# A change to a kernel

A Trainium2 kernel in Tile. Each change is traced through the code before it is run; then its result is given, and at the end why.

## The inputs

From the reference program:

~~~python
kernel_name = 'mk_adaln_ffn_d1_seqx_r4_c95fc1'
~~~

The reference program's inputs, by name, type and shape:

~~~text
x: float32 [32, 64, 1024]
itok_B_8_3872: int32 [32]
L0_cond_log_dt: float32 [64]
L0_cond_C: float32 [64, 64, 2]
L0_cond_log_A_real: float32 [64, 64]
L0_cond_A_imag: float32 [64, 64]
L0_cond_D: float32 [64]
L0_ffn_gate_qweight: int32 [128, 2752]
L0_ffn_gate_scales: float16 [8, 2752]
L0_ffn_gate_zeros: int32 [8, 344]
L0_ffn_up_qweight: int32 [128, 2752]
L0_ffn_up_scales: float16 [8, 2752]
L0_ffn_up_zeros: int32 [8, 344]
L0_ffn_down_qweight: int32 [344, 1024]
L0_ffn_down_scales: float16 [22, 1024]
L0_ffn_down_zeros: int32 [22, 128]
~~~

## The kernel

This version passes the check below. Parts that the changes do not touch are left out, as marked.

~~~python
from contextlib import ExitStack, nullcontext
import numpy as np
import concourse.bass as bass
import concourse.tile as tile
from concourse import mybir
from concourse._compat import with_exitstack
F32 = mybir.dt.float32
F16 = mybir.dt.float16
F8 = mybir.dt.float8e4
# ... lines 10 to 15 stand in the diff
PSUM = bass.MemoryType.PSUM
DRAM = bass.MemoryType.DRAM
B, H, L, N = 32, 64, 1024, 64
# ... lines 19 to 31 stand in the diff
LN2_LO = -2.12194440e-4
TWO_PI = 6.283185307179586
EXPM1 = (0.00139338, 0.00836325, 0.04166646, 0.16666577, 0.5, 1.0)
def split_bits(v, *bits):
    parts = []
    for b in bits:
        e = np.floor(np.log2(abs(v)))
        q = 2.0 ** (e - b + 1)
        p = np.floor(v / q) * q
        parts.append(float(p))
        v -= p
    return parts + [float(np.float32(v))]
C1, C2, C3 = split_bits(TWO_PI, 8, 8)
NCONST = 108
def shape_constants():
    c = np.zeros((128, NCONST), np.float32)
    c[:, 0:32] = np.arange(32)
    c[:, 32:64] = 32 * np.arange(32)
# ... lines 50 to 55 stand in the diff
def head_coefficients(nc, side, co, temp, prm, sgn, h0, nh):
    t = lambda n=1: temp([128, n, nh], F32) if n > 1 else temp([128, nh], F32)
    ts, tt, stt = nc.vector.tensor_scalar, nc.vector.tensor_tensor, nc.vector.scalar_tensor_tensor
    gt, gs = side.tensor_tensor, side.tensor_scalar
    hs = slice(h0, h0 + nh)
    wide = lambda a: a.unsqueeze(1).to_broadcast([128, 2, nh])
    def expm1_parts(x):
        n = x.shape[1] if len(x.shape) == 3 else 1
        k, r, q, p2 = t(n), t(n), t(n), t(n)
        ts(k, x, LOG2E, MAGIC, ALU.mult, ALU.add)
        ts(k, k, -MAGIC, None, ALU.add)
        stt(r, k, -LN2_HI, x, ALU.mult, ALU.add)
        stt(r, k, -LN2_LO, r, ALU.mult, ALU.add)
        ts(p2.bitcast(I32), k, 127.0, 8388608.0, ALU.add, ALU.mult)
        ts(q, r, EXPM1[0], None, ALU.mult)
        for c in EXPM1[1:]:
            stt(q, q, c, r, ALU.add, ALU.mult)
        return q, p2
    ex = t(2)
    ts(ex, prm[:, 0:2, hs], -87.0, 88.0, ALU.max, ALU.min)
    q, p2 = expm1_parts(ex)
    stt(ex, q, 1.0, p2, ALU.add, ALU.mult)
# ... lines 78 to 81 left out
    stt(na, ea, -1.0, dt, ALU.mult, ALU.mult)
    tt(w, aim, dt, ALU.mult)
    yield
    ts(wh, w, 1.0 / TWO_PI, MAGIC / 8192.0, ALU.mult, ALU.add)
    ts(wh, wh, -MAGIC / 8192.0, None, ALU.add)
    stt(wl, wh, -C1, w, ALU.mult, ALU.add)
# ... lines 88 to 104 left out
    nc.scalar.activation(sh, fr, AF.Sin, scale=3.1415925)
    nc.scalar.activation(sn, fr, AF.Sin, scale=6.283185)
# ... lines 107 to 135 left out
def decay_tables_wide(nc, pool, co, cst, h0, nh):
# ... lines 137 to 143 left out
    yield [xd[:, h:h + 8] for h in range(0, nh, 8)]
def phase_tables(nc, side, pool, co, cst, h0, nh):
    ts, tt, stt = nc.vector.tensor_scalar, nc.vector.tensor_tensor, nc.vector.scalar_tensor_tensor
    hs = slice(h0, h0 + nh)
    idx = cst[:, 0:64].unsqueeze(1).to_broadcast([128, nh, 64])
    per = lambda a, n: a[:, hs].unsqueeze(2).to_broadcast([128, nh, n])
    t = lambda name, n: pool.tile([128, nh, n], F32, name=name)
    off1, off2 = cst[:, 64:65], cst[:, 65:66]
    ph, pl = t("ph", 64), t("pl", 64)
    tt(ph, per(co["wh"], 64), idx, ALU.mult)
    side.tensor_tensor(pl, per(co["wl"], 64), idx, ALU.mult)
    r1, r2 = t("r1", 64), t("r2", 32)
    ts(r1, ph, off1, MAGIC, ALU.add, ALU.add)
    ts(r2, ph[:, :, 32:], off2, MAGIC, ALU.add, ALU.add)
    stt(r1, r1, MAGIC, ph, ALU.subtract, ALU.subtract)
    stt(r2, r2, MAGIC, ph[:, :, 32:], ALU.subtract, ALU.subtract)
    stt(r1, r1, off1, pl, ALU.subtract, ALU.subtract)
    stt(r2, r2, off2, pl[:, :, 32:], ALU.subtract, ALU.subtract)
    for r in (r1, r2):
        nc.scalar.activation(r, r, AF.Sin, scale=3.1415925)
    for r in (r1, r2):
        sq_op = nc.scalar.activation(r, r, AF.Square, scale=1.4142135623730951)
    return r1, r2, sq_op
def kernel_factors(nc, pool, co, xd, s1, s2, h0, nh):
    tt, stt = nc.vector.tensor_tensor, nc.vector.scalar_tensor_tensor
    per = lambda a: a[:, h0:h0 + nh].unsqueeze(2).to_broadcast([128, nh, 32])
    t = lambda name: pool.tile([128, 8, 32], F32, name=name, bufs=2)[:, :nh, :]
    e1, e2 = t("e1t"), t("e2t")
    stt(e2, s1[:, :, :32], 1.0, xd[:, :, :32], ALU.subtract, ALU.mult)
    stt(e1, s1[:, :, 32:], 1.0, per(co["ab"][:, 0]), ALU.subtract, ALU.mult)
    stt(s2, s2, 1.0, per(co["ab"][:, 1]), ALU.subtract, ALU.mult)
# ... lines 175 to 180 stand in the diff
    def tile(self, shape, dtype, name):
        return self.take(shape, dtype, name)
class Core:
    def __init__(self, ctx, tc, io):
        self.tc, self.nc, self.io = tc, tc.nc, io
        pool = lambda name, **k: ctx.enter_context(tc.tile_pool(name=name, **k))
        self.keep = pool("keep", bufs=1)
# ... lines 188 to 212 stand in the diff
            self.ps[place] = self.ps_stack[place].enter_context(self.tc.tile_pool(
                name=f"ps_{place}_{mode}", bufs=PLACES[place, mode], space=PSUM,
                side="left" if place == "a" else "right"))
            self.ps_mode[place] = mode
    def need(self, *keys):
        while not self.ready.issuperset(keys):
            next(self.unpacking)
    def psum(self, name, place="a"):
        shape = [128, 2 if self.ps_mode[place] == "pair" else 1, 512]
        return self.ps[place].tile(shape, F32, name=name, tag=place)
    def pool_first(self, out, a, b, op):
        with self.tc.high_priority(offset=300):
            self.nc.gpsimd.tensor_tensor(out, a, b, op)
    def dve(self, ns):
        self.lag = max(-LAG_LIMIT, min(LAG_LIMIT, self.lag + ns))
    def act(self, ns):
        self.lag = max(-LAG_LIMIT, min(LAG_LIMIT, self.lag - ns))
    def scratch(self, tiles):
        spaces = [[t.rearrange("p g t -> p (g t)") if len(t.shape) == 3 else t.rearrange("p g k t -> p (g k t)"), 0]
                  for t in tiles]
        def take(shape, dt, name=None):
            n = 1
            for d in shape[1:]:
                n *= d
            size = n * SIZE[dt] // 2
            for sp in spaces:
                if sp[1] + size <= sp[0].shape[1]:
                    v = sp[0][:shape[0], sp[1]:sp[1] + size].bitcast(dt)
                    sp[1] += size
                    if len(shape) == 3:
                        v = v.rearrange("p (a b) -> p a b", b=shape[2])
                    return v
            raise ValueError(name)
        return take
    def after(self, key):
        return self.tc.issue_after(self.marks[key]) if key in self.marks else nullcontext()
    def mark(self, key, inst):
        self.marks[key] = inst.ins
    def load_params(self, take):
        nc, io = self.nc, self.io
        self.prm = take([128, 5, H], F32)
        nc.sync.dma_start(self.prm, io["prm"])
        self.cst = self.keep.tile([128, NCONST], F32, name="cst")
        nc.sync.dma_start(self.cst, io["cst"])
    def load_small(self):
        nc, io, take = self.nc, self.io, self.take
        self.lens = take([128, B], I32)
        nc.sync.dma_start(self.lens, io["lens"])
        self.sgu = take([128, NT, GH], F16)
# ... lines 262 to 267 stand in the diff
        nc.vector.tensor_copy(lf, self.lens)
        self.mask = self.keep.tile([128, 8, B], F32, name="mask")
        nc.vector.tensor_tensor(
            self.mask,
            self.cst[:, 68:76].unsqueeze(2).to_broadcast([128, 8, B]),
            lf.unsqueeze(1).to_broadcast([128, 8, B]),
            ALU.is_lt,
        )
        nc.vector.tensor_scalar(self.mask, self.mask, 1.0 / KSCALE, None, ALU.mult)
    def scale_ratios(self, s16, nt, g, name, last_factor):
        nc, keep = self.nc, self.keep
        ratio = keep.tile([128, nt, g - 1], F32, name=name + "r")
        last = keep.tile([128, nt], F32, name=name + "l")
        s, z = self.take([128, nt, g], F32), self.take([128, nt, g], F32)
        nc.scalar.copy(s, s16)
        for t0, t1, p0, p1, f in last_factor:
            nc.scalar.mul(last[p0:p1, t0:t1], s[p0:p1, t0:t1, g - 1], f)
        nc.vector.tensor_scalar(z, s, 0.0, 2.0 ** -60, ALU.is_equal, ALU.mult)
        nc.vector.tensor_tensor(s, s, z, ALU.add)
        for t0 in range(0, nt, 11):
            t1 = min(nt, t0 + 11)
            nc.vector.reciprocal(z[:, t0:t1], s[:, t0:t1])
        nc.vector.tensor_tensor(ratio, s[:, :, : g - 1], z[:, :, 1:], ALU.mult)
# ... lines 291 to 297 stand in the diff
                             skip_group_check=True)
        kb = pool.tile([32, 2, 8, 32], F16, name="kb", bufs=2)[:, :, :nh, :]
        nc.scalar.activation(kb[:, 0], q, AF.Copy, scale=KSCALE)
        nc.vector.scalar_tensor_tensor(kb[:, 1], q, KSCALE, kb[:, 0], ALU.mult, ALU.subtract)
        for k in range(2):
            (nc.scalar if h0 < 8 else nc.sync).dma_start(
                self.kpad[h0:h0 + nh, k, 128:].rearrange("h (a b) -> a h b", b=32), kb[:, k])
        self.known.update(range(h0, h0 + nh))
    def taps(self, pool, h0):
        if h0 // 16 not in self.dm:
            dm = pool.tile([1, 16, 32], F32, name="dm") if h0 >= 32 else self.take([1, 16, 32], F32)
            self.nc.sync.dma_start(dm, self.io["dpad"][:, h0:h0 + 16, :])
            self.dm[h0 // 16] = dm
    def group(self, pool, h0, nh, xd, tables=None):
        nc, co = self.nc, self.co
        side = nc.vector
        self.taps(pool, h0)
        with self.after("dve" if h0 >= 32 else ("y", 15)):
            s1, s2, sq_op = phase_tables(nc, side, tables or pool, co, self.cst, h0, nh)
        self.mark(("sq", h0), sq_op)
        self.dve(3900)
        self.act(3000)
        yield
        with self.after("dve" if h0 >= 32 else None):
            e1, e2, last = kernel_factors(nc, pool, co, xd[:, h0 % 8:h0 % 8 + nh], s1, s2, h0, nh)
        self.mark(("e", h0), last)
        self.dve(2100)
        self.factors = e1, e2
        yield
        self.make_kernel(pool, e1, e2, h0, nh)
        yield
    def groups(self, pool, tables, starts):
        steps = decay_tables_wide(self.nc, tables, self.co, self.cst, starts[0], 8 * len(starts))
        next(steps)
        for _ in range(4):
            yield
        with self.after("act"):
            xds = next(steps)
        self.act(2000 * len(xds))
        yield
        for h0, xd in zip(starts, xds):
            yield from self.group(pool, h0, 8, xd)
    def conv_fetch(self, k):
        self.raw[k] = [self.take([128, 32 * B], d) for d in (F32, F16, F16)]
        self.us[k] = [r.rearrange("p (c h b) -> p c h b", h=4, b=B) for r in self.raw[k]]
        self.nc.sync.dma_start(self.raw[k][0], self.io["xF"][k])
    def conv_split(self, k, after):
        u, uh, ul = self.us[k]
        with self.after(("sq", after)):
            self.nc.scalar.copy(uh, u)
        with self.after(("e", after)):
            self.nc.vector.tensor_tensor(ul, u, uh, ALU.subtract)
        self.us[k] = uh, ul
    def conv_load(self, h0):
        nc = self.nc
        u = self.cv.tile([128, 8, 4, B], F32, name="u", bufs=1)
        nc.sync.dma_start(u.rearrange("p c h b -> p (c h b)"), self.io["xF"][h0 // 4])
        uh = self.cv.tile([128, 8, 4, B], F16, name="uh")
        ul = self.cv.tile([128, 8, 4, B], F16, name="ul")
        nc.scalar.copy(uh, u)
        self.act(1000)
        nc.vector.tensor_tensor(ul, u, uh, ALU.subtract)
        self.dve(1200)
        return uh, ul
    def toeplitz(self, h):
# ... lines 363 to 369 stand in the diff
            t0 = self.cv.tile([128, 2, L], F16, name="t0", bufs=3)
        self.nc.sync.dma_start(
            t0, bass.AP(self.kpad.tensor, self.kpad.offset + h * 2304 + 1, ap=[[1, 128], [1152, 2], [1, L]])
        )
        return t0
    def conv_head(self, hh):
        nc = self.nc
        h = hh % 16
        for k in range(hh, hh + 4):
            if k // 4 not in self.us and k // 16 == hh // 16:
                self.us[k // 4] = self.conv_load(4 * (k // 4))
        for k in range(hh, hh + (16 if hh < 16 else 3)):
            if k not in self.t0 and k // 16 == hh // 16 and k in self.known:
                self.t0[k] = self.toeplitz(k)
# ... lines 384 to 390 stand in the diff
                nc.tensor.matmul(
                    q[:, d:, h % 2, :], t0[:, lw, 128 * d:128 * d + 128], uu[:, 0:8 - d, h % 4, :],
                    start=(d == 0 and k == 0 and h % 2 == 0), stop=(d == 7 and k == 2 and h % 2 == 1),
                    skip_group_check=True,
                )
            yield
        if h % 2 == 1:
            ts = slice(32 * (h - 1), 32 * (h + 1))
            y = self.cv.tile([128, 8, 2, B], F32, name="y", bufs=2)
# ... lines 400 to 407 stand in the diff
            self.dve(660)
            self.act(570)
# ... lines 410 to 465 stand in the diff
            self.mark("dve", self.nc.vector.tensor_scalar(q, q, col, None, ALU.mult))
        else:
            self.act(220 + 370 * n)
            self.mark("act", self.nc.scalar.activation(q, q, AF.Copy, scale=col))
    def products(self, i, b, v):
        nc = self.nc
        if b == 0:
            hl = self.ihl[:, i]
        else:
            hl = self.fw.tile([128, 2, 512], F16, name="spill", bufs=1)
        nc.scalar.copy(hl[:, 0], v)
        self.act(520)
# ... lines 478 to 514 stand in the diff
            if g < GH - 1:
                self.rescale(q, self.rgu[:, ct, g:g + 1], 2)
                yield
        last = self.lgu[:, ct:ct + 1]
        if ct < 21:
            sg = self.fw.tile([128, 2, 512], F32, name="sg", tag="sg", bufs=2)
            nc.scalar.activation(sg, q, AF.Silu, scale=last)
            self.act(1000)
            self.sg[ct] = sg
        elif ct < 42:
            v = self.fw.tile([128, 2, 512], F32, name="v", bufs=1)
            nc.vector.scalar_tensor_tensor(v, q, last, self.sg.pop(ct - 21), ALU.mult, ALU.mult)
            self.dve(1200)
            for b in range(2):
                self.products(ct - 21, b, v[:, b])
        else:
            sg = self.fw.tile([128, 2, 512], F32, name="sg", tag="sg", bufs=2)
            v = self.fw.tile([128, 2, 512], F32, name="v", bufs=1)
            lo, hi = slice(0, 64), slice(64, 128)
            nc.scalar.activation(sg[hi], q[lo], AF.Silu, scale=last[lo])
            nc.vector.scalar_tensor_tensor(v[hi], q[hi], last[hi], sg[hi], ALU.mult, ALU.mult)
            for b, ic in enumerate(self.ic):
# ... lines 537 to 571 stand in the diff
        xr = pool([128, 2, 512], F32) if callable(pool) else pool.tile([128, 2, 512], F32, name="xr", tag="sg", bufs=2)
# ... lines 573 to 606 stand in the diff
                active.remove(a)
# ... lines 608 to 617 stand in the diff
                while credit[side] >= 1:
                    credit[side] -= 1
                    next(side, None)
@with_exitstack
def tile_ssm_ffn(ctx, tc, io):
    nc = tc.nc
    c = Core(ctx, tc, io)
    keep = c.keep
    def drain(gens):
        for u, ahead in zip(gens, gens[2:] + [None, None]):
            for n, _ in enumerate(u):
# ... lines 629 to 636 stand in the diff
    kg = kg_stack.enter_context(tc.tile_pool(name="kg", bufs=1))
    take = c.scratch(c.x[1])
    c.load_params(take)
    zero = take([H, 2, 128], F16)
    nc.gpsimd.memset(zero, 0.0)
    warm = take([128, 1], F32)
    nc.vector.memset(warm, 0.0)
    nc.scalar.activation(warm, warm, AF.Exp)
    co = c.co = {k: keep.tile([128, H], F32, name=k) for k in ("wh", "wl", "na")}
    co["ab"] = keep.tile([128, 2, H], F32, name="ab")
# ... lines 647 to 652 stand in the diff
    nc.sync.dma_start(c.kpad[:, :, 0:128], zero)
    next(unpacks[0])
    next(unpacks[1])
    for k in range(2, 4):
        c.conv_fetch(k)
    c.taps(kg, 16)
    xd = [decay_tables(nc, kg, co, c.cst, h0) for h0 in (0, 8)]
    next(steps)
    next(steps)
    tables = ScratchPool(take)
# ... lines 663 to 669 stand in the diff
            pass
        for h in range(h0, h0 + 4):
            c.t0[h] = c.toeplitz(h)
        busy(8 - 4 * k)
        c.conv_split(k, h0)
    next(g8)
    next(g8)
    c.masks()
    with c.after(("sq", 8)):
        xd += [decay_tables(nc, kg, co, c.cst, h0) for h0 in (16, 24)]
    tc.no_sync_barrier()
    g16, g24 = (c.group(kg, h0, 8, xd[h0 // 8]) for h0 in (16, 24))
    def ratios_gu():
        c.rgu, c.lgu = c.scale_ratios(c.sgu, NT, GH, "gu", [
            (0, 21, 0, 128, 1.0), (21, 42, 0, 128, 0.0625), (42, 43, 0, 64, 1.0), (42, 43, 64, 128, 0.0625)])
    def ratios_dn():
        c.rdn, c.ldn = c.scale_ratios(c.sdn, GH, GI, "dn", [(0, 8, 0, 128, 16.0)])
    def kernel_8():
        next(g8)
        for k in (2, 3):
            c.conv_split(k, 8)
# ... lines 691 to 698 stand in the diff
    next(g24)
    def second():
        next(g24)
        c.us[4] = c.conv_load(16)
        for _ in range(6):
            yield
        next(g16)
        for h in range(16, 19):
            c.t0[h] = c.toeplitz(h)
        for _ in range(14):
            yield
# ... lines 710 to 716 stand in the diff
    def slowly(gen):
        for _ in gen:
# ... lines 719 to 725 stand in the diff
            c.prm = take([128, 5, H], F32)
            nc.sync.dma_start(c.prm, io["prm"])
            yield from slowly(head_coefficients(nc, nc.vector, co, take, c.prm, c.cst[:, 66:67], 32, 32))
            yield from slowly(c.groups(kg2, ScratchPool(take), (32, 40, 48, 56)))
        for blk in (2, 3):
            yield from c.conv(blk)
    def residuals():
        take = c.scratch(c.x[0])
        c.res = [c.residual(take, n0, 3) for n0 in (0, 2, 4, 6)]
        yield
    late_it = late()
    sides = {
        0: [(unpack_it, RATES["first"][0], False), (second(), RATES["first"][1], True)],
        1: [(unpack_it, RATES["second"], False)],
        2: [(unpack_it, RATES["pairs"], False)],
        3: [(late_it, RATES["late"], False)],
# ... lines 742 to 758 stand in the diff
    A = np.asarray
    xt = A(x).transpose(2, 1, 0)
    C = A(L0_cond_C)
    log_dt = np.broadcast_to(A(L0_cond_log_dt)[None, :], (N, H))
    prm = np.stack([A(L0_cond_log_A_real).T, log_dt, A(L0_cond_A_imag).T, C[:, :, 0].T, C[:, :, 1].T], 1)
    dpad = np.zeros((1, H, 32), np.float32)
# ... lines 765 to 771 stand in the diff
        "prm": np.concatenate([prm, prm], 0),
        "cst": shape_constants(),
        "dpad": dpad,
# ... lines 775 to 784 stand in the diff
    import concourse.bacc as bacc
    from concourse.bass_utils import run_bass_kernel_spmd
    arrays = layout(**inputs)
    nc = bacc.Bacc("TRN2", target_bir_lowering=False, num_devices=1)
    io = {k: nc.dram_tensor(k, v.shape, mybir.dt.from_np(v.dtype), kind="ExternalInput").ap()
          for k, v in arrays.items()}
    io["out"] = nc.dram_tensor("out", (L, H * B), F32, kind="ExternalOutput").ap()
    with tile.TileContext(nc) as tc:
        tile_ssm_ffn(tc, io)
    r = run_bass_kernel_spmd(nc, [arrays], core_ids=[0])
    out = r.results[0]["out"].reshape(L, H, B)
    return np.ascontiguousarray(out.transpose(2, 1, 0))
~~~

## The check

Each version is built for the chip and then run in the instruction-level simulator with its race detector on. The run must end, and the outputs must be finite and agree with the reference within bounds. A version can fail by a data race, a semaphore race, a deadlock, NaN or inf, wrong values, a read of memory that it has not written, or a refusal by the build. The simulator fills memory that was never written with NaN and refuses most reads of bytes that still belong to an earlier tile. Tile gives a tile its slot at its first write; tiles of one tag take their slots in the order in which the code first writes them, while other ready work may be reordered; a deadlock over slots is found when the kernel is built.

## Change 1, to the kernel above

~~~diff
--- before.py
+++ after.py
@@ -10,6 +10,7 @@
 I32 = mybir.dt.int32
 I8 = mybir.dt.int8
 U8 = mybir.dt.uint8
+U16 = mybir.dt.uint16
 AF = mybir.ActivationFunctionType
 ALU = mybir.AluOpType
 SIZE = {F32: 4, I32: 4, F16: 2}
@@ -19,13 +20,12 @@
 INTER = 2752
 GH, GI = 8, 22
 NT = 43
-GU_CHUNKS = [(0, 512), (512, 512), (1024, 512), (1536, 512), (2048, 512), (2560, 192)]
+NI = 21
+PIECE, DPIECE, ZBYTES = 2048, 2816, 66560
 KSCALE = 64.0
-PLACES = {("a", "pair"): 1, ("a", "single"): 2, ("b", "pair"): 3, ("b", "single"): 6}
+PLACES = {("a", "pair"): 1, ("a", "single"): 2, ("b", "pair"): 3}
 MAGIC = 12582912.0
-LOW_NIBBLES = 0x0F0F0F0F
-UNPACK_SPLIT_NS, UNPACK_NIBBLE_NS = 900, 600
-RATES = {"first": (0.06, 2.6), "second": 0.14, "pairs": 0.25, "late": 1.35}
+RATES = {"first": (0.1, 5.2), "second": 0.5, "pairs": 0.45, "late": 2.4}
 LAG_LIMIT = 6000.0
 LOG2E = 1.4426950408889634
 LN2_HI = 0.693359375
@@ -50,6 +50,7 @@
     c[:64, 64], c[64:, 64] = 0.0, -0.25
     c[:64, 65], c[64:, 65] = -0.25, 0.0
     c[:64, 66], c[64:, 66] = 2.0, -2.0
+    c[:, 67] = np.array([0, 4] * 64, np.int32).view(np.float32)
     c[:, 76] = 1.0
     c[:, 68:76] = np.arange(128)[:, None] + 128 * np.arange(8)[None, :]
     return c
@@ -175,6 +176,15 @@
     tt(e1, e1, s2, ALU.add)
     last = tt(e1, e1, xd[:, :, 32:], ALU.mult)
     return e1, e2, last
+class Later:
+    def __init__(self, make, *args):
+        self.make, self.args, self.gen = make, args, None
+    def __iter__(self):
+        return self
+    def __next__(self):
+        if self.gen is None:
+            self.gen = self.make(*self.args)
+        return next(self.gen)
 class ScratchPool:
     def __init__(self, take):
         self.take = take
@@ -188,25 +198,26 @@
         self.cv = pool("cv", bufs=2)
         self.fw = pool("fw", bufs=2)
         self.up_stack = ctx.enter_context(ExitStack())
-        self.up = self.up_stack.enter_context(tc.tile_pool(name="up", bufs=2, side="right"))
+        self.up = self.up_stack.enter_context(tc.tile_pool(name="up", bufs=3, side="right"))
         self.dram = pool("dram", bufs=1, space=DRAM)
         self.ps, self.ps_stack, self.ps_mode = {}, {}, {}
         for place in "ba":
             self.ps_stack[place] = ctx.enter_context(ExitStack())
-            self.banks(place, "single")
+            self.banks(place, "single" if place == "a" else "pair")
         self.lag = 0.0
         self.kpad = self.dram.tile([H, 2, 1152], F16, name="kpad")
         self.dm, self.known, self.ready = {}, set(), set()
         self.marks = {}
         self.sg, self.t0, self.us, self.raw = {}, {}, {}, {}
+        self.passed, self.loaded = {}, {}
         keep = self.keep
-        self.wgu = [[keep.tile([128, GH, min(w, 2688 - w0)], F8, name=f"w{which}{w0}") for w0, w in GU_CHUNKS]
-                    for which in range(2)]
+        self.w = keep.tile([128, NI, 2, GH, 128], F8, name="w")
         self.wmix = keep.tile([128, GH, 128], F8, name="wmix")
         self.x = [[keep.tile([128, 8, 512], F16, name=f"x{k}{b}") for k in "hl"] for b in range(2)]
         self.ihl = keep.tile([128, 21, 2, 512], F16, name="ihl")
         self.ic = [keep.tile([128, 512], F16, name=f"ic{b}") for b in range(2)]
         self.spill = self.dram.tile([21, 128, 2, 512], F16, name="spill")
+        self.zc = self.dram.tile([128, ZBYTES // 128], U8, name="zc")
     def banks(self, place, mode):
         if self.ps_mode.get(place) != mode:
             self.ps_stack[place].close()
@@ -262,6 +273,18 @@
         nc.sync.dma_start(self.sgu, io["sgu"])
         self.sdn = take([128, GH, GI], F16)
         nc.sync.dma_start(self.sdn, io["sdn"])
+    def zero_points(self, take):
+        nc = self.nc
+        ts, stt = nc.vector.tensor_scalar, nc.vector.scalar_tensor_tensor
+        raw = take([128, ZBYTES // 512], I32)
+        nc.sync.dma_start(raw, self.io["zeros"])
+        t = take([128, ZBYTES // 512], I32)
+        lanes, out = raw.bitcast(U16), t.bitcast(U16)
+        ts(out, lanes, 4, 0x0F00, ALU.logical_shift_right, ALU.bitwise_and)
+        ts(lanes, lanes, 0x000F, None, ALU.bitwise_and)
+        nc.vector.tensor_tensor(out, out, lanes, ALU.bitwise_or)
+        ts(out, out, 0x3F3F, None, ALU.bitwise_xor)
+        nc.sync.dma_start(self.zc, t.bitcast(U8))
     def masks(self):
         nc = self.nc
         lf = self.take([128, B], F32)
@@ -291,7 +314,7 @@
         return ratio, last
     def make_kernel(self, pool, e1, e2, h0, nh):
         nc = self.nc
-        q = self.psum("kq")[:32, 0, :32 * nh].rearrange("p (h n) -> p h n", n=32)
+        q = self.psum("kq", "b" if h0 < 16 else "a")[:32, 0, :32 * nh].rearrange("p (h n) -> p h n", n=32)
         nc.tensor.matmul(q, self.cst[0:1, 76:108], self.dm[h0 // 16][:, h0 % 16:h0 % 16 + nh], start=True, stop=False, skip_group_check=True)
         for h in range(nh):
             nc.tensor.matmul(q[:, h, :], e1[:, h, :], e2[:, h, :], start=False, stop=(h == nh - 1),
@@ -363,7 +386,7 @@
         halves = lambda t: t.rearrange("p (k l) -> p k l", k=2)
         if h < 8 or h == 15:
             j = h % 15
-            t0 = halves(self.wgu[j % 2][1 + j // 2].rearrange("p g w -> p (g w)").bitcast(F16))
+            t0 = halves(self.w[:, 5 + 2 * j:7 + 2 * j].rearrange("p i k g w -> p (i k g w)").bitcast(F16))
         elif 11 <= h < 15:
             t0 = halves(self.raw[h - 11][0].bitcast(F16))
         else:
@@ -384,7 +407,7 @@
         uh, ul = self.us[hh // 4]
         t0 = self.t0[hh]
         if h % 2 == 0:
-            self.cq = self.psum("cq", "b" if hh < 16 else "a")[:, 0].rearrange("p (c h b) -> p c h b", h=2, b=B)
+            self.cq = self.psum("cq")[:, 0].rearrange("p (c h b) -> p c h b", h=2, b=B)
         q = self.cq
         for d in range(8):
             for k, (lw, uu) in enumerate(((0, uh), (0, ul), (1, uh))):
@@ -400,8 +423,9 @@
             yv = y.rearrange("p g h b -> p g (h b)")
             xh, xl = self.x[hh // 16 % 2]
             with self.tc.high_priority(offset=100), nullcontext():
-                self.mark(("y", hh), nc.vector.tensor_tensor(
-                    y, q, self.mask.unsqueeze(2).to_broadcast([128, 8, 2, B]), ALU.mult))
+                masked = nc.vector.tensor_tensor(y, q, self.mask.unsqueeze(2).to_broadcast([128, 8, 2, B]), ALU.mult)
+                self.mark(("y", hh), masked)
+                self.mark("dve", masked)
                 nc.scalar.copy(xh[:, :, ts], yv)
                 split = nc.vector if h == 15 else nc.gpsimd
                 split.tensor_tensor(xl[:, :, ts], yv, xh[:, :, ts], ALU.subtract)
@@ -410,56 +434,37 @@
     def conv(self, blk):
         for h in range(16):
             yield from self.conv_head(16 * blk + h)
-    def unpack(self, src, zsrc, dst, rows, w):
-        nc, up = self.nc, self.up
-        ts = nc.vector.tensor_scalar
-        p = up.tile([128, 512], I32, name="upk_p")[:rows, :w]
-        nc.sync.dma_start(p, src)
-        z = up.tile([128, 2, 64], I32, name="upk_z")[:rows, :, :w // 8]
-        nc.sync.dma_start(z[:, 0], zsrc)
-        yield
-        a = up.tile([128, 2, 512], I32, name="upk_a", bufs=1)[:rows, :, :w]
-        m = up.tile([128, 8, 512], F8, name="upk_m")[:rows, :, :w]
+    def unpack(self, dst, src, z0, key):
+        nc = self.nc
+        n = dst.shape[1]
+        raw = dst.bitcast(U8)
+        nc.sync.dma_start(raw, bass.AP(src.tensor, src.offset, ap=[[src.ap[0][0], 64], [0, 2], [1, n]]))
+        z = self.up.tile([128, DPIECE], U8, name="z")[:, :n]
+        nc.sync.dma_start(z, bass.AP(self.zc.tensor, self.zc.offset + z0, ap=[[0, 128], [1, n]]))
+        yield
         with self.after("dve"):
-            ts(z[:, 1], z[:, 0], 4, None, ALU.logical_shift_right)
-            ts(z, z, LOW_NIBBLES, -1, ALU.bitwise_and, ALU.bitwise_xor)
-            ts(a[:, 0], p, LOW_NIBBLES, None, ALU.bitwise_and)
-            ts(a[:, 1], p, 4, LOW_NIBBLES, ALU.logical_shift_right, ALU.bitwise_and)
-        self.dve(UNPACK_SPLIT_NS * w / 512)
-        yield
-        minus = z.bitcast(I8)
-        for j in range(8):
-            q = a[:, j % 2].bitcast(U8).rearrange("p (c e b) -> p e c b", e=2, b=4)[:, :, :, j // 2]
-            out = m[:, j, :].rearrange("p (c e) -> p e c", e=2)
+            nc.vector.tensor_scalar(dst.bitcast(U16), dst.bitcast(U16), self.cst[:, 67:68].bitcast(I32), 0x0F0F,
+                                    ALU.logical_shift_right, ALU.bitwise_and)
+        self.dve(150 + n / 8)
+        cuts = list(range(0, n, 1024)) + [n]
+        for a, b in zip(cuts, cuts[1:]):
+            lanes = dst[:, a:b].bitcast(I32)
+            nc.gpsimd.tensor_tensor(lanes, lanes, z[:, a:b].bitcast(I32), ALU.add)
+        yield
+        for a, b in zip(cuts, cuts[1:]):
             with self.after("dve"):
-                nc.vector.tensor_tensor(out, q, minus, ALU.add, saturate=False)
-            self.dve(UNPACK_NIBBLE_NS * w / 512)
-            if j % 2 == 1 and j < 7:
-                yield
-        nc.sync.dma_start(dst.rearrange("(r j) w -> r j w", j=8), m)
-    def unpack_gu(self, which, w0, w):
-        md = self.dram.tile([L, w], F8, name=f"m{which}{w0}")
-        yield from self.unpack(
-            self.io["qgu"][which, :, w0:w0 + w], self.io["zgu"][which, :, w0 // 8:(w0 + w) // 8], md, 128, w)
-        load = lambda d, a, b: self.nc.sync.dma_start(d, md[:, a:b].rearrange("(g p) w -> p g w", p=128))
-        full = min(w, 2688 - w0)
-        load(self.wgu[which][w0 // 512], 0, full)
-        self.ready.add((which, w0 // 512))
-        if full < w:
-            load(self.wmix[:, :, 64 * which:64 * which + 64], full, w)
-    def unpack_dn(self, i, w0, w):
-        rows = (128, 128, 88)[i]
-        md = self.dram.tile([rows * 8, w], F8, name=f"md{i}_{w0}")
-        yield from self.unpack(
-            self.io["qdn"][128 * i:128 * i + rows, w0:w0 + w],
-            self.io["zdn"][128 * i:128 * i + rows, w0 // 8:(w0 + w) // 8], md, rows, w)
-        ng = rows * 8 // 128
-        wd = self.wd[i][w0 // 512]
-        self.ready.add(("dn", i, w0 // 512))
-        self.nc.sync.dma_start(wd[:, 0:ng], md[:ng * 128, :].rearrange("(g p) w -> p g w", p=128))
-        if i == 2:
-            for half in range(2):
-                self.nc.sync.dma_start(wd[64 * half:64 * half + 64, 5], md[640:704, :])
+                nc.vector.tensor_scalar(dst[:, a:b], raw[:, a:b], -64.0, None, ALU.add, saturate=False)
+            self.dve(150 + (b - a) / 2)
+            if b == n:
+                self.ready.add(key)
+            yield
+    def unpack_gu(self, i):
+        if i < NI:
+            return self.unpack(self.w[:, i].rearrange("p k g w -> p (k g w)"), self.io["qgu"][i], PIECE * i, ("gu", i))
+        return self.unpack(self.wmix.rearrange("p g w -> p (g w)"), self.io["qmix"], PIECE * NI, ("gu", NI))
+    def unpack_dn(self, k, half):
+        return self.unpack(self.wd[k][:, 11 * half:11 * half + 11].rearrange("p g w -> p (g w)"), self.io["qdn"][k, half],
+                           PIECE * NI + 1024 + DPIECE * (2 * k + half), ("dn", k, half))
     def rescale(self, q, col, n=1):
         if self.lag <= 0:
             self.dve(130 + 535 * n)
@@ -478,37 +483,41 @@
         self.pool_first(hl[:, 1], v, hl[:, 0], ALU.subtract)
         if b == 1:
             nc.sync.dma_start(self.spill[i], hl)
-    def gu_one(self, ct, b, place):
-        nc = self.nc
-        q = self.psum("chq", place)[:, 0]
-        cols = slice(128 * (ct % 21), 128 * (ct % 21) + 128)
+    def rescale_two(self, q, cols):
+        if self.lag <= 0:
+            self.dve(1200)
+            self.mark("dve", self.nc.vector.tensor_tensor(q, q, cols.to_broadcast([128, 2, 512]), ALU.mult))
+        else:
+            self.act(1180)
+            for k in range(2):
+                self.mark("act", self.nc.scalar.activation(q[:, k], q[:, k], AF.Copy, scale=cols[:, k]))
+    def gu_one(self, i, b, place):
+        nc = self.nc
+        self.need(("gu", i))
+        q = self.psum("chq", place)
         xh, xl = self.x[b]
         for g in range(GH):
-            lw = self.wgu[ct // 21][0][:, g, cols]
-            nc.tensor.matmul(q, lw, xh[:, g, :], start=(g == 0), stop=False, skip_group_check=True)
-            nc.tensor.matmul(q, lw, xl[:, g, :], start=False, stop=(g == GH - 1), skip_group_check=True)
+            for k in range(2):
+                lw = self.w[:, i, k, g, :]
+                nc.tensor.matmul(q[:, k], lw, xh[:, g, :], start=(g == 0), stop=False, skip_group_check=True)
+                nc.tensor.matmul(q[:, k], lw, xl[:, g, :], start=False, stop=(g == GH - 1), skip_group_check=True)
             if g < GH - 1:
-                self.rescale(q, self.rgu[:, ct, g:g + 1])
+                self.rescale_two(q, self.rgu[:, i:i + NI + 1:NI, g:g + 1])
                 yield
-        last = self.lgu[:, ct:ct + 1]
-        if ct < 21:
-            sg = self.fw.tile([128, 2, 512], F32, name="sg", tag="sg", bufs=2)[:, 0]
-            nc.scalar.activation(sg, q, AF.Silu, scale=last)
-            self.act(580)
-            self.sg[ct] = sg
-        else:
-            v = self.fw.tile([128, 2, 512], F32, name="v", bufs=1)[:, 0]
-            nc.vector.scalar_tensor_tensor(v, q, last, self.sg.pop(ct - 21), ALU.mult, ALU.mult)
-            self.dve(660)
-            self.products(ct - 21, b, v)
+        sg = self.fw.tile([128, 2, 512], F32, name="sg", tag="sg", bufs=2)[:, 0]
+        nc.scalar.activation(sg, q[:, 0], AF.Silu, scale=self.lgu[:, i:i + 1])
+        self.act(580)
+        v = self.fw.tile([128, 2, 512], F32, name="v", bufs=1)[:, 0]
+        nc.vector.scalar_tensor_tensor(v, q[:, 1], self.lgu[:, NI + i:NI + i + 1], sg, ALU.mult, ALU.mult)
+        self.dve(660)
+        self.products(i, b, v)
         yield
     def gu_pair(self, ct, place):
         nc = self.nc
-        self.need(*((k, ct % 21 // 4 if ct < 42 else 5) for k in ((ct // 21,) if ct < 42 else (0, 1))))
+        self.need(("gu", ct % 21 if ct < 42 else 21))
         q = self.psum("chq", place)
-        cols = slice(128 * (ct % 21 % 4), 128 * (ct % 21 % 4) + 128)
         for g in range(GH):
-            lw = self.wmix[:, g] if ct == 42 else self.wgu[ct // 21][ct % 21 // 4][:, g, cols]
+            lw = self.wmix[:, g] if ct == 42 else self.w[:, ct % NI, ct // NI, g, :]
             for b, (xh, xl) in enumerate(self.x):
                 nc.tensor.matmul(q[:, b], lw, xh[:, g, :], start=(g == 0), stop=False, skip_group_check=True)
                 nc.tensor.matmul(q[:, b], lw, xl[:, g, :], start=False, stop=(g == GH - 1), skip_group_check=True)
@@ -537,35 +546,35 @@
                 nc.scalar.copy(ic[hi], v[hi, b])
                 nc.vector.tensor_tensor(ic[lo], v[hi, b], ic[hi], ALU.subtract)
         yield
-    def dn_chain(self, nt, blk, place):
-        nc = self.nc
-        self.need(*(("dn", i, nt // 4) for i in range(3)))
-        q = self.psum("chq", place)[:, 0]
+    def dn_pair(self, k, blk, place):
+        nc = self.nc
+        self.need(*(("dn", k, half) for half in range(2)))
+        q = self.psum("chq", place)
         for g in range(GI):
-            lw = self.wd[g // 8][nt // 4][:, g % 8, 128 * (nt % 4):128 * (nt % 4) + 128]
+            while blk % 2 == 1 and g < 21 and not self.loaded.get((blk, g)):
+                yield
+            for j in range(2):
+                lw = self.wd[k][:, g, 128 * j:128 * j + 128]
+                if g < 21:
+                    nc.tensor.matmul(q[:, j], lw, self.ihl[:, g, 0], start=(g == 0), stop=False, skip_group_check=True)
+                    nc.tensor.matmul(q[:, j], lw, self.ihl[:, g, 1], start=False, stop=False, skip_group_check=True)
+                else:
+                    nc.tensor.matmul(q[:, j], lw, self.ic[blk % 2], start=False, stop=True, skip_group_check=True)
             if g < 21:
-                nc.tensor.matmul(q, lw, self.ihl[:, g, 0], start=(g == 0), stop=False, skip_group_check=True)
-                nc.tensor.matmul(q, lw, self.ihl[:, g, 1], start=False, stop=False, skip_group_check=True)
-                self.rescale(q, self.rdn[:, nt, g:g + 1])
-                if nt == 7 and blk % 2 == 0:
+                self.rescale_two(q, self.rdn[:, 2 * k:2 * k + 2, g:g + 1])
+                self.passed[blk, g] = self.passed.get((blk, g), 0) + 1
+                if blk % 2 == 0 and self.passed[blk, g] == 4:
                     nc.sync.dma_start(self.ihl[:, g], self.spill[g])
+                    self.loaded[blk + 1, g] = True
                 yield
-            else:
-                nc.tensor.matmul(q, lw, self.ic[blk % 2], start=False, stop=True, skip_group_check=True)
-        rows, cols = slice(128 * nt, 128 * nt + 128), slice(512 * blk, 512 * blk + 512)
-        if blk == 3:
-            xr = self.res[nt // 2]
-        elif nt % 2 == 0:
-            xr = self.xr = self.residual(self.fw, nt, blk)
-        else:
-            xr = self.xr
-        xr = xr[:, nt % 2]
-        o = self.fw.tile([128, 512], F16, name="o", bufs=3)
-        self.act(580)
-        for part in ((slice(0, 256), slice(256, 512)) if (blk, nt) == (3, 7) else (slice(0, 512),)):
-            nc.scalar.activation(o[:, part], q[:, part], AF.Copy, scale=self.ldn[:, nt:nt + 1])
-            (nc.gpsimd if blk < 3 else nc.vector).tensor_tensor(xr[:, part], xr[:, part], o[:, part], ALU.add)
-        nc.sync.dma_start(self.io["out"][rows, cols], xr)
+        xr = self.res[k] if blk == 3 else self.residual(self.fw, 2 * k, blk)
+        o = self.fw.tile([128, 2, 512], F16, name="o", bufs=2)
+        self.act(1180)
+        for j in range(2):
+            n = 2 * k + j
+            nc.scalar.activation(o[:, j], q[:, j], AF.Copy, scale=self.ldn[:, n:n + 1])
+            (nc.gpsimd if blk < 3 else nc.vector).tensor_tensor(xr[:, j], xr[:, j], o[:, j], ALU.add)
+            nc.sync.dma_start(self.io["out"][128 * n:128 * n + 128, 512 * blk:512 * blk + 512], xr[:, j])
         yield
     def residual(self, pool, n0, blk):
         rows, cols = slice(128 * n0, 128 * n0 + 256), slice(512 * blk, 512 * blk + 512)
@@ -573,34 +582,39 @@
         self.nc.sync.dma_start(
             xr, self.io["xT"].rearrange("l h b -> l (h b)")[rows, cols].rearrange("(k p) t -> p k t", p=128))
         return xr
-def roll(c, items, sides, spare):
+def roll(c, items, sides, wide):
     items, active = list(items), []
     used = {"a": 0, "b": 0}
     stage, credit = 0, {}
-    def place(s, kind):
-        for where in "ba":
-            room = PLACES[where, kind] if kind == "pair" or where == "b" else spare[s]
-            if used[where] == 0 and room:
-                c.banks(where, kind)
-            if c.ps_mode[where] == kind and used[where] < room:
-                return where
+    def place(s):
+        if used["b"] < PLACES["b", "pair"]:
+            return "b"
+        if s in wide and used["a"] == 0:
+            return "a"
+        return None
     def begin():
         nonlocal stage
-        where = place(*items[0][:2]) if items else None
+        where = place(items[0][0]) if items else None
         if where is None:
             return None
-        s, kind, make = items.pop(0)
+        s, make = items.pop(0)
         if s != stage:
             for side, _, must in sides.get(stage, ()):
                 for _ in side if must else ():
                     pass
             stage = s
+        if where == "a":
+            c.banks("a", "pair")
         used[where] += 1
-        active.append((s, make(where), where))
+        active.append([s, make(where), where, 0])
         return active[-1]
     while items or active:
         begin()
         for a in list(active):
+            if not items and len(active) > 2 and a[3] > 1 + min(o[3] for o in active) and a[3] == max(o[3] for o in active):
+                a[3] -= 0.25
+                continue
+            a[3] += 1
             try:
                 next(a[1])
             except StopIteration:
@@ -608,10 +622,11 @@
                 used[a[2]] -= 1
                 new = begin()
                 if new:
+                    new[3] += 1
                     next(new[1])
             if any(o[0] < stage for o in active):
                 continue
-            if stage in sides and c.ps_mode["a"] == "pair" and used["a"] == 0 and stage in (3, 4):
+            if stage not in wide and used["a"] == 0:
                 c.banks("a", "single")
             for side, rate, _ in sides.get(stage, ()):
                 credit[side] = credit.get(side, 0.0) + rate
@@ -629,8 +644,7 @@
                 if n == 1 and ahead is not None:
                     next(ahead)
                 yield
-    unpacks = ([c.unpack_gu(which, w0, w) for w0, w in GU_CHUNKS for which in range(2)]
-               + [c.unpack_dn(i, w0, 512) for w0 in (0, 512) for i in range(3)])
+    unpacks = [c.unpack_gu(i) for i in range(NI + 1)] + [Later(c.unpack_dn, k, half) for k in range(4) for half in range(2)]
     unpack_it = c.unpacking = drain(unpacks)
     c.take = c.scratch([c.ihl])
     kg_stack = ExitStack()
@@ -647,6 +661,7 @@
     steps = head_coefficients(nc, nc.vector, co, take, c.prm, c.cst[:, 66:67], 0, 32)
     next(steps)
     c.taps(kg, 0)
+    c.zero_points(take)
     c.load_small()
     for k in range(2):
         c.conv_fetch(k)
@@ -663,7 +678,7 @@
     def busy(n):
         e1, e2 = (e.rearrange("p h n -> p (h n)") for e in c.factors)
         for _ in range(n):
-            nc.tensor.matmul(c.psum("wq")[:, 0, :128], e1, e2, start=True, stop=True)
+            nc.tensor.matmul(c.psum("wq", "b")[:, 0, :128], e1, e2, start=True, stop=True)
     g8 = c.group(kg, 8, 8, xd[1])
     for k, h0 in enumerate((0, 4)):
         for _ in c.group(kg, h0, 4, xd[0], tables):
@@ -691,8 +706,9 @@
     events = {7: kernel_8, 56: ratios_gu, 72: ratios_dn}
     for i, _ in enumerate(c.conv(0)):
         if i in events:
-            events[i]()
-        if i % 8 == 0 and 16 <= i <= 96:
+            with c.after("dve"):
+                events[i]()
+        if i % 8 == 0 and 32 <= i <= 104:
             next(unpack_it)
     next(g16)
     next(g16)
@@ -710,7 +726,7 @@
         next(g24)
         kg_stack.close()
         wdp = ctx.enter_context(tc.tile_pool(name="wdp", bufs=1))
-        c.wd = [[wdp.tile([128, (8, 8, 6)[i], 512], F8, name=f"wd{i}{half}") for half in range(2)] for i in range(3)]
+        c.wd = [wdp.tile([128, GI, 256], F8, name=f"wd{k}") for k in range(4)]
         for _ in range(10):
             yield
         yield from c.conv(1)
@@ -719,7 +735,7 @@
             for _ in range(7):
                 yield
     def late():
-        c.need(*(("dn", i, k) for i in range(3) for k in range(2)))
+        c.need(*(("dn", k, half) for k in range(4) for half in range(2)))
         c.up_stack.close()
         with tc.tile_pool(name="kg2", bufs=1, side="right") as kg2:
             take = c.scratch(c.x[0])
@@ -742,17 +758,16 @@
         4: [(late_it, RATES["late"], True)],
         6: [(residuals(), 1.0, True)],
     }
-    spare = {0: 0, 1: 2, 3: 1, 4: 0, 6: 2, 7: 2}
     def one(s, b):
-        return [(s, "single", lambda where, ct=ct: c.gu_one(ct, b, where)) for i in range(4) for ct in (i, 21 + i)]
+        return [(s, lambda where, i=i: c.gu_one(i, b, where)) for i in range(4)]
     def pairs(s, i0):
         order = [ct for i in range(i0, 21) for ct in (i, 21 + i)] + [42]
-        return [(s, "pair", lambda where, ct=ct: c.gu_pair(ct, where)) for ct in order]
+        return [(s, lambda where, ct=ct: c.gu_pair(ct, where)) for ct in order]
     def down(s, blk):
-        return [(s, "single", lambda where, nt=nt: c.dn_chain(nt, blk, where)) for nt in range(8)]
+        return [(s, lambda where, k=k: c.dn_pair(k, blk, where)) for k in range(4)]
     items = one(0, 0) + one(1, 1) + pairs(2, 4) + down(3, 0) + down(4, 1) + pairs(5, 0) + down(6, 2) + down(7, 3)
     c.lag = 0.0
-    roll(c, items, sides, spare)
+    roll(c, items, sides, (1, 2, 5, 6, 7))
 def layout(x, itok_B_8_3872, L0_cond_log_dt, L0_cond_C, L0_cond_log_A_real, L0_cond_A_imag, L0_cond_D,
            L0_ffn_gate_qweight, L0_ffn_gate_scales, L0_ffn_gate_zeros, L0_ffn_up_qweight, L0_ffn_up_scales,
            L0_ffn_up_zeros, L0_ffn_down_qweight, L0_ffn_down_scales, L0_ffn_down_zeros):
@@ -765,7 +780,18 @@
     dpad[0, :, 0] = A(L0_cond_D)
     gs, us, ds = A(L0_ffn_gate_scales), A(L0_ffn_up_scales), A(L0_ffn_down_scales)
     cols = np.concatenate([gs[:, :2688], us[:, :2688], gs[:, 2688:], us[:, 2688:]], 1)
-    zgu = np.stack([A(L0_ffn_gate_zeros), A(L0_ffn_up_zeros)], 0)
+    def byte_rows(q):
+        return np.ascontiguousarray(q).view(np.uint8).reshape(*q.shape, 4).transpose(0, 2, 1).reshape(-1, q.shape[1])
+    def zero_bytes(z):
+        return np.ascontiguousarray(z).view(np.uint8)
+    qgu = np.stack([byte_rows(A(q)) for q in (L0_ffn_gate_qweight, L0_ffn_up_qweight)], 0).reshape(2, GH, 64, INTER)
+    qdn = byte_rows(A(L0_ffn_down_qweight))
+    qdn = np.concatenate([qdn, qdn[-32:]], 0).reshape(2, 11, 64, 4, 256)
+    zgu = np.stack([zero_bytes(A(z)) for z in (L0_ffn_gate_zeros, L0_ffn_up_zeros)], 0)
+    zdn = zero_bytes(A(L0_ffn_down_zeros)).reshape(2, 11, 4, 128)
+    zeros = np.concatenate([
+        zgu[:, :, :1344].reshape(2, GH, NI, 64).transpose(2, 0, 1, 3).ravel(),
+        zgu[:, :, 1344:].transpose(1, 0, 2).ravel(), zdn.transpose(2, 0, 1, 3).ravel()])
     io = {
         "xT": xt,
         "xF": xt.reshape(8, 128, 16, 4 * B)[:, ::-1].transpose(2, 1, 0, 3).reshape(16, 128, 32 * B),
@@ -775,10 +801,10 @@
         "lens": np.broadcast_to(A(itok_B_8_3872)[None, :], (128, B)),
         "sgu": cols.reshape(GH, NT, 128).transpose(2, 1, 0),
         "sdn": ds.reshape(GI, 8, 128).transpose(2, 1, 0),
-        "zgu": np.repeat(zgu, 16, 1),
-        "zdn": np.repeat(A(L0_ffn_down_zeros), 16, 0),
-        "qgu": np.stack([A(L0_ffn_gate_qweight), A(L0_ffn_up_qweight)], 0),
-        "qdn": A(L0_ffn_down_qweight),
+        "zeros": np.ascontiguousarray(np.repeat(zeros, 2).reshape(128, ZBYTES // 128)).view(np.int32),
+        "qgu": qgu[..., :2688].reshape(2, GH, 64, NI, 128).transpose(3, 2, 0, 1, 4).reshape(NI, 64, PIECE),
+        "qmix": qgu[..., 2688:].transpose(2, 1, 0, 3).reshape(64, PIECE // 2),
+        "qdn": qdn.transpose(3, 0, 2, 1, 4).reshape(4, 2, 64, DPIECE),
     }
     return {k: np.ascontiguousarray(v) for k, v in io.items()}
 def kernel(**inputs):
~~~

### Trace

1. Hunks in order.
   - Constants: U16, NI, PIECE, DPIECE, ZBYTES; PSUM place "b" has pair mode only.
   - `cst[:, 67]` holds int32 0/4. `Later` delays `unpack_dn`.
   - Pools: `up` has bufs 3. `wgu` becomes `w`. New DRAM tile `zc`, new dicts `passed` and `loaded`.
   - `zero_points` is added.
   - `kq` below head 16 and `wq` go to "b"; `cq` always goes to "a".
   - Toeplitz scratch moves to `self.w[:, 5+2j:7+2j]`. "dve" is also marked at the mask multiply.
   - `unpack` works in place (DVE, GpSimd, DVE).
   - `rescale_two`, `gu_one` with two banks, `dn_pair`.
   - `roll` has new placement and throttle. Driver and `layout` follow.

2. Weight bytes. `byte_rows` puts byte b of int32 row r at row 4r+b. The source AP `[[2048, 64], [0, 2], [1, n]]` sends byte row r to partitions 2r and 2r+1. Column 67 shifts by 0 on even and 4 on odd partitions, and `& 0x0F0F` follows. Partition 2r+e holds nibble e, so k = 8·row+2b+e, the old order. A u16 shift by 4 pulls the upper byte's low nibble into bits 4 to 7 of the lower byte, and the mask removes it. The denormal constant travels by DMA as bits; the Trainium skill's raw-bit text says a 4-byte pointer scalar arrives raw. Closed.

3. Zero bytes. Each byte hl is repeated, so a u16 is 0xhlhl. `>>4 & 0x0F00` gives h<<8, `& 0x000F` gives l, OR gives 0x0h0l, and XOR 0x3F3F gives 63-z per byte. Adding q gives 48..78, so no carry leaves a byte. The int32 add is on GpSimd with all three operands I32, which the GPSIMD page calls exact and wrapping. Then -64 gives q-z-1, in -16..14, exact in F8. The old code computed q + (z xor -1) = q-z-1. Same value.

4. Lengths. gu: 21·2·8·64 = 21504 bytes, doubled 43008 = 21·2048. mix: 2·8·32·2 = 1024. dn: 22·512·2 = 22528 = 8·2816. Sum 66560 = ZBYTES; per partition 520 bytes = 130 int32. Offsets in `unpack_dn` start at 43008+1024 with index 2k+half, matching `zdn.transpose(2, 0, 1, 3)`. The zero order (i, which, g, w) matches `w`; mix order (g, which, 32) matches `wmix`.

5. Down weights: 1376 byte rows + 32 = 1408 = 22·64. The last group is rows 2688..2751 twice, as the old two-half load had it and as `ic` in high/low halves needs. `wd[k][:, 11*half:...]` has 11·256 = 2816 columns. Cuts are 0, 1024, 2048, 2816, and the key is added at b == n. Closed.

6. Who writes `zc` before its read? `c.zero_points(take)` comes before `next(unpacks[0])` in the driver. The read is an AP on `self.zc.tensor`, the form also used for `kpad`; Tile sees the same DRAM tensor. The `z` tile is written by DMA over all n columns before the GpSimd add. Three buffers serve the current piece plus two ahead.

7. In-place last step: `dst[:, a:b]` from `raw[:, a:b]`, equal addresses and 1-byte elements. A two-port split would read and write the same halves, so no shifted overlap exists. Closed.

8. Does unpacking hit Toeplitz scratch? h = 0..7 uses w items 5..20, h = 15 uses 5..6; 2·2048 bytes = 2048 F16 = 2·1024, right. Unpack calls at i = 32..104 step 8 are ten. Each of pieces 0..3 has 4 yields, piece 0 and 1 already at the first, so each takes three drain yields: pieces 0..2 take nine, and call ten is piece 3 with n = 0. The n == 1 advance has touched pieces 2, 3, 4. Piece 5 starts at n == 1 of piece 3, after conv(0). Closed.

9. `Later` and `wd`: piece 22 starts at n == 1 of piece 20. `c.wd` is made early in `second()`, which is drained before stage 1, while stage 0 needs only pieces 0..3 and its side rate is 0.1. The attribute exists by then.

10. PSUM: b pair 3·2 = 6 banks, a single 2 or pair 1·2, total 8. Could pair mode replace "a" while conv holds it? `begin` drains the must sides of the old stage, then calls `c.banks("a", "pair")`; stage 0 drains `second`, stage 4 drains `late_it`. In stages 3 and 4 `place` never returns "a", and sides run only when no older item is active. If the single switch were missed, `cq` and `kq` still slice index 0 of a pair tile. Closed.

11. `gu_one`: `i:i+22:21` selects i and i+21. Each k has its own bank with start at g = 0; `rescale_two` multiplies PSUM by one SBUF tensor, so only one input is in PSUM. The scalar branch uses `cols[:, k]`, [128, 1]. SiLU takes k = 0, the product k = 1, matching `w` with gate first.

12. `dn_pair` deadlock in Python? Stage 3 has three slots: k = 0, 1, 2, then k = 3 when k = 0 ends. blk 1 may start while k = 3 runs; it yields until `loaded[(1, g)]`, set at `passed == 4`. k = 3 advances every round, so the wait ends. The spill DMA is emitted after the fourth reader's matmuls, and blk 1 reads only after it in code order. blk 3 is alike with four slots. The throttle takes 0.25 off the maximum, so it always lets go.

13. Could stage 5 `products` overwrite `ihl[:, g]` before blk 1, k = 3 reads it? That chain starts earlier and moves one g per round. The first write of `ihl[:, 0]` comes after about 8 rounds, the next ones some 5 rounds apart. The reader stays ahead. Before blk 0, g = 20 is read about 20 rounds after start, while `ct` 41 and 42 finish within about 8.

14. Slots of tag "sg": `gu_one` uses its tile at once; gate and up pairs finish in start order, so two live tiles suffice. `residual` takes and frees at chain end. `res[k]`: 4·4096 = 16384 bytes = both `x[0]` tiles.

15. Space: `w` is 43008 bytes, as the old 2·8·2688. `wd` is 22528 both ways. `up` falls to 8448 from 17408. `o` grows from 3072 to 4096. The `x[1]` scratch gains 2·520 bytes; its total includes left-out lines and cannot be formed.

16. "dve" edges point from later instructions to an earlier mask multiply or rescale, so they form no cycle. At i = 7 the `events` wrapper has at most an earlier mark.

17. The weight DMA pairs a [128, n] tile with a [64, 2, n] source, equal in element count; whether the builder takes unequal shapes is not settled by the lines. The DMA page allows a repeated source.

18. Weighing: no fault was found in values, order, banks or slots. The riskiest new access is the `ihl` reload shared by blk 0 and 1, closed by `self.passed[blk, g] == 4` with the `loaded` wait. Remaining risks are a build refusal from step 17 or the scratch in step 15. The forecast is a pass.

Verdict before the run: it passes the check (chance of passing: 80 in 100).

### Result

The version passed the check.

## Why change 1 passed

A near version produced NaN or inf:

~~~text
NonfiniteError: o_4192 has 18 nonfinite elements, 0.0274658203125%
~~~

From that version to this one:

~~~diff
--- before.py
+++ after.py
@@ -709,5 +709,5 @@
             with c.after("dve"):
                 events[i]()
-        if i % 4 == 0 and 32 <= i <= 104:
+        if i % 8 == 0 and 32 <= i <= 104:
             next(unpack_it)
     next(g16)
~~~

The weak place is the F16 Toeplitz scratch lent from the weight tile: `self.w[:, 5 + 2 * j:7 + 2 * j]`. Head 15 has j = 0, so its table lies in items 5 and 6. It is loaded at head 1, once `kernel_8` has made head 15 known, and read when i is 120 to 127. No unpack of piece 5 or 6 may be issued in between. Tile keeps program order on overlapping accesses, so an early unpack gives no race, only wrong table data.

`if i % 8 == 0 and 32 <= i <= 104` makes 10 calls. Pieces 0 to 2 take nine and piece 3 takes one; piece 5 starts only at call 11.

With `i % 4` there are 19 calls. Call 11 (i = 72) issues the DMA into item 5 and call 14 (i = 84) the one into item 6, both before head 15 reads. By call 19 item 5 holds finished F8 weights and item 6 holds bytes 48 to 78. Read as F16 these are finite but wrong, so the nonfinite values likely come later, from an F16 overflow. The 18 elements at 0.0274658203125% imply 65536 = 128·512, the size of one `o[:, j]` write in `dn_pair`, and the name `o_4192` matches that F16 tile, `name="o"`. The message does not say how the values became nonfinite. The rule comes from the code.

On a chip. No chip run of this version is shown, and a pass in the simulator leaves that open.

The trace in hindsight. The forecast was right. Step 8 decided it: ten calls, three drain yields for each of pieces 0 to 2, piece 5 untouched until call 11. That recounts correctly, and the near version fails on exactly this count. Step 18 names the `ihl` reload as the riskiest access, while the tight margin was one drain call in step 8. Step 13's "some 5 rounds apart" is an estimate. Step 15 rested on left-out lines and step 17 left builder behaviour open; the pass settles both for the build: the scratch fits and the unequal shapes are accepted.

To carry over. When a weight tile doubles as scratch, count the generator calls, prefetch included, and check that the first write to each borrowed slice is issued after the last scratch read; automatic ordering preserves a wrong program order silently.
